# A change to a kernel

A Trainium2 kernel in raw Bass. Each change is traced through the code before it is run; then its result is given, and at the end why.

## The inputs

From the reference program:

~~~python
kernel_name = 'mk_xattn_ffn_d1_seqx_r4_3314e6'
~~~

The reference program's inputs, by name, type and shape:

~~~text
x: float32 [4, 512, 256]
ctx_1024: float32 [4, 1024, 256]
L0_xattn_cos: float32 [1024, 32]
L0_xattn_sin: float32 [1024, 32]
L0_xattn_ln_lat_g: float32 [256]
L0_xattn_ln_lat_b: float32 [256]
L0_xattn_ln_ctx_g: float32 [256]
L0_xattn_ln_ctx_b: float32 [256]
L0_xattn_Wq: float32 [256, 1024]
L0_xattn_Wkv: float32 [256, 2048]
L0_xattn_Wo: float32 [1024, 256]
L0_xattn_bo: float32 [256]
L0_ffn_expert_sel: float32 [16, 256]
L0_ffn_keys: float32 [16, 256, 128]
L0_ffn_values: float32 [16, 128, 256]
~~~

## The kernel

This version passes the check below. Parts that the changes do not touch are left out, as marked.

~~~python
from contextlib import ExitStack
import concourse.bass as bass
from concourse import mybir
F32 = mybir.dt.float32
F32R = mybir.dt.float32r
ALU = mybir.AluOpType
ACT = mybir.ActivationFunctionType
P = 128
DMA = 16
B, NQ, D = 4, 512, 256
S = 1024
HEADS, DH = 16, 64
INNER = HEADS * DH
KT = D // P
PAIRS = HEADS // 2
NPAIR = B * PAIRS
STEPS = 8
ALL = B * NQ
EXPERTS, HID = 16, 128
CHUNKS = ALL // 512
PER = 512 // P
# ... lines 22 to 27 stand in the diff
TILES = B * S // P
EPS = 1e-5
# ... lines 30 to 35 stand in the diff
def wait(eng, sem, value):
    if isinstance(value, int) and value <= 0:
        return
    eng.wait_ge(sem, value)
# ... lines 40 to 43 left out
def shared_state(nc, st):
    def sb(name, shape, dt=F32):
        return st.enter_context(nc.sbuf_tensor(name, shape, dt))
    def sem(name):
        return st.enter_context(nc.semaphore(name))
    sh = Shared()
    sh.yT = sb("yT", [P, 2, ALL])
    sh.ident = sb("ident", [P, P])
    sh.x2_head = sb("x2_head", [P, PER, D])
    sh.xT_hi = sb("xT_hi", [P, 2, KT, NQ], F32R)
    sh.xT_lo = sb("xT_lo", [P, 2, KT, NQ], F32R)
# ... lines 55 to 60 left out
    sh.o_raw = sb("o_raw", [P, NQ])
    sh.den = sb("den", [P, NQ])
# ... lines 63 to 69 left out
    sh.w_raw = sb("w_raw", [P, 4 * D])
    sh.job_ps = [st.enter_context(nc.psum_tensor(f"job_ps{i}", [P, 512], F32)) for i in range(2)]
# ... lines 72 to 96 left out
def product(pe, out, terms, start=True, stop=True):
    for i, (lhsT, rhs) in enumerate(terms):
        mm = pe.matmul(out, lhsT, rhs, start=start and i == 0, stop=stop and i == len(terms) - 1)
    return mm
def project_y(pe, sh, n, mt, bank, w_hi, w_lo, par, at=WO_AT):
# ... lines 102 to 138 left out
def add_y(dve, sh, n, mt, bank, bias=None):
    wait(dve, sh.y_projected, 2 * n + 1 + mt)
    wait(dve, sh.y_added, 2 * n - 1 + mt)
    at = n // PAIRS * NQ
# ... lines 143 to 163 left out
def store_gates(sp, sh, sel_dram, c):
    wait(sp, sh.gate_ready, 2 * c + 2)
# ... lines 166 to 172 stand in the diff
        def sb(name, shape, dt=F32):
            return st.enter_context(nc.sbuf_tensor(name, shape, dt))
        def psum(name, shape):
            return st.enter_context(nc.psum_tensor(name, shape, F32))
        def sem(name):
            return st.enter_context(nc.semaphore(name))
        yT, ident, job_ps, x2_head = sh.yT, sh.ident, sh.job_ps, sh.x2_head
        xT_hi, xT_lo, ctxT_hi, ctxT_lo = sh.xT_hi, sh.xT_lo, sh.wide_hi, sh.wide_lo
        o_raw, den, k32, w_raw = sh.o_raw, sh.den, sh.k32, sh.w_raw
# ... lines 182 to 185 left out
        sin_sb = sb("sin_sb", [P, S])
        col_sb = sb("col_sb", [P, 10])
        ctx_raw = [sb(f"ctx_raw{i}", [P, D]) for i in range(2)]
        x_raw = sb("x_raw", [P, D])
        bn_c = sb("bn_c", [P, 6])
        bn_x = sb("bn_x", [P, 6])
        mv_c = [sb(f"mv_c{i}", [P, 2]) for i in range(2)]
# ... lines 193 to 199 stand in the diff
        ctx_n = sb("ctx_n", [P, D])
# ... lines 201 to 206 stand in the diff
        rstd_h = sb("rstd_h", [P, PER])
        w_hi = [sb("w_hi0", [P, WC], F32R), sh.w_hi1]
        w_lo = [sb("w_lo0", [P, WC], F32R), sh.w_lo1]
        wv_raw = sb("wv_raw", [P, KT * DUO])
        wv_hi = [sb(f"wv_hi{i}", [P, KT * DUO], F32R) for i in range(2)]
# ... lines 212 to 215 left out
        q_hi = [sb(f"q_hi{i}", [P, NQ], F32R) for i in range(2)]
        q_lo = [sb(f"q_lo{i}", [P, NQ], F32R) for i in range(2)]
        sh.o_hi = [sb("o_hi0", [P, NQ], F32R), sh.o_hi1]
        sh.o_lo = [sb("o_lo0", [P, NQ], F32R), sh.o_lo1]
        v_sb = [sb(f"v_sb{i}", [P, STEPS * DUO]) for i in range(2)]
# ... lines 221 to 223 left out
        score_ps = [psum(f"score_ps{i}", [P, 2, NQ]) for i in range(2)]
        o_ps = psum("o_ps", [P, NQ])
        side_ps = psum("side_ps", [P, NQ])
        consts_loaded = sem("consts_loaded")
        ident_zero = sem("ident_zero")
        sin_signed = sem("sin_signed")
        ones_ready = sem("ones_ready")
        cols_loaded = sem("cols_loaded")
# ... lines 232 to 237 stand in the diff
        power_ready = sem("power_ready")
        rstd_ready = sem("rstd_ready")
        normed = sem("normed")
        turned = sem("turned")
        affine_done = sem("affine_done")
        tile_hi = sem("tile_hi")
        tile_split = sem("tile_split")
        w_loaded = sem("w_loaded")
        w_hi_done = sem("w_hi_done")
        w_stored = sem("w_stored")
        w_fetched = sem("w_fetched")
        wv_loaded = sem("wv_loaded")
        wv_hi_done = sem("wv_hi_done")
        wv_split = sem("wv_split")
# ... lines 252 to 254 left out
        k_evac = sem("k_evac")
# ... lines 256 to 263 left out
        q_hi_done = sem("q_hi_done")
        q_split = sem("q_split")
        v_projected = sem("v_projected")
        v_stored = sem("v_stored")
# ... lines 268 to 281 left out
        head_rstd = sem("head_rstd")
# ... lines 283 to 288 left out
        g_lat, b_lat, g_ctx, b_ctx, bo = (col_sb[:, 2 * i:2 * i + 2] for i in range(5))
        def w_part(w, which, k):
            at = (which * KT + k) * P
            return w[:, at:at + P]
# ... lines 293 to 316 stand in the diff
        @block.sync
# ... lines 318 to 327 stand in the diff
                for which, src, off in ((0, Wq, 0), (1, Wkv, 0)):
                    at = which * KT * P
                    sp.dma_start(w_raw[:, at:at + KT * P].rearrange("c (k n) -> c k n", k=KT),
                                 src[:, w * P + off:(w + 1) * P + off].rearrange("(k c) n -> c k n", k=KT)
# ... lines 332 to 334 left out
            def load_v_weights(j):
                wait(sp, wv_split, j)
                sp.dma_start(wv_raw[:].rearrange("c (k n) -> c k n", k=KT),
                             Wkv[:, INNER + j * DUO:INNER + (j + 1) * DUO].rearrange("(k c) n -> c k n", k=KT)
                             ).then_inc(wv_loaded, DMA)
# ... lines 340 to 358 left out
            def swap_half(half):
                sp.wait_ge(k_evac, half + 1)
                for q in range(4):
                    a, b = 32 * q, 32 * (q ^ 1)
                    sp.dma_start(k_half(k_swap, half)[a:a + 32, :], k_half(k32, half)[b:b + 32, :]
                                 ).then_inc(half_swapped[half], DMA)
# ... lines 365 to 369 left out
                    sp.dma_start(k_swap[a:a + 32, :], k32[b:b + 32, :]).then_inc(k_swapped, DMA)
            def load_keys(lot):
# ... lines 372 to 400 stand in the diff
            store_v_pack(1)
            load_v_weights(2)
            def iteration(n):
                p = n + 1
                if p < NPAIR:
                    swap_k(p)
# ... lines 407 to 413 stand in the diff
                if n > 0:
                    turn_den(sp, sh, n - 1)
                if n + 3 < PAIRS:
# ... lines 417 to 454 left out
        def _(pool):
            pool.memset(ident[:], 0.0).then_inc(ident_zero, 1)
            pool.wait_ge(ident_zero, 1)
            pool.affine_select(out=ident[:], in_=ident[:], compare_op=ALU.not_equal, fill=1.0, base=0,
                               pattern=[[-1, P]], channel_multiplier=1).then_inc(ident_ready, 1)
            def rstd(t):
# ... lines 461 to 474 stand in the diff
                pool.tensor_copy(ctx_at(ctxT_hi, t), ctx_t32[:]).then_inc(tile_hi, 1)
                if has_x(t):
                    pool.tensor_copy(x_at(xT_hi, t), x_t32[:]).then_inc(tile_hi, 1)
                pool.wait_ge(tile_hi, blocks(t + 1))
                pool.tensor_tensor(ctx_at(ctxT_lo, t), ctx_t32[:], ctx_at(ctxT_hi, t),
                                   ALU.subtract).then_inc(tile_split, 1)
                if has_x(t):
                    pool.tensor_tensor(x_at(xT_lo, t), x_t32[:], x_at(xT_hi, t), ALU.subtract).then_inc(tile_split, 1)
            def split_weights(w):
                par = w % 2
                pool.wait_ge(w_loaded, 3 * DMA * (w + 1))
# ... lines 486 to 492 stand in the diff
                pool.tensor_tensor(w_lo[par][:], w_raw[:, 0:WC], w_hi[par][:], ALU.subtract).then_inc(w_split, 1)
            def split_v_weights(j):
                par = j % 2
# ... lines 496 to 502 stand in the diff
            def rope_times(p):
                pool.wait_ge(k_swapped, 4 * DMA * p)
                pool.tensor_tensor(k_swap[:], k_swap[:], sin_sb[:], ALU.mult).then_inc(k_times, 1)
            def rope_first(half):
                pool.wait_ge(half_swapped[half], 4 * DMA)
                part = k_half(k_swap, half)
# ... lines 509 to 515 stand in the diff
                    pool.tensor_scalar(x_nh[i], x2_head[:, i, :], mv_h[:, i, 0:1], rstd_h[:, i:i + 1],
                                       ALU.subtract, ALU.mult).then_inc(head_normed, 1)
            def split_keys(lot):
                pool.wait_ge(key_hi_done, lot + 1)
                pool.tensor_tensor(lot_part(ctxT_lo, lot), key_raw[lot][:], lot_part(ctxT_hi, lot),
                                   ALU.subtract).then_inc(sh.key_split, 1)
            for slot in range(2):
                pool.memset(var_sb[slot][:], 1.0).then_inc(power_ready, 1)
# ... lines 524 to 543 stand in the diff
                    rstd(t)
                if p < NPAIR:
                    rope_times(p)
                if n + 2 < PAIRS:
# ... lines 548 to 560 left out
        def _(pe):
            def split_terms(par, which, rhs_hi, rhs_lo):
                terms = []
                for k in range(KT):
                    hi, lo = w_part(w_hi[par], which, k), w_part(w_lo[par], which, k)
                    terms += [(hi, rhs_hi(k)), (hi, rhs_lo(k)), (lo, rhs_hi(k))]
                return terms
            def ctx_cols(t, p, half):
                return lambda k: t[:, p // PAIRS % 2, k, half * 512:(half + 1) * 512]
            def x_cols(t, p):
                return lambda k: t[:, p // PAIRS % 2, k, :]
            def turn_tile(t, bank, c_n, x_rows_):
                for k in range(KT):
                    tr = pe.transpose(bank[:, k * P:(k + 1) * P], c_n[:, k * P:(k + 1) * P], ident[:])
                if has_x(t):
                    for k in range(KT):
                        tr = pe.transpose(bank[:, D + k * P:D + (k + 1) * P], x_rows_[:, k * P:(k + 1) * P], ident[:])
                tr.then_inc(turned, 1)
# ... lines 579 to 583 left out
            def k_product(p, half):
                product(pe, job_ps[half][:], split_terms(p % 2, 1, ctx_cols(ctxT_hi, p, half),
                                                         ctx_cols(ctxT_lo, p, half))).then_inc(k_projected, 1)
# ... lines 587 to 593 stand in the diff
                elif FIRST_TILES + n <= TILES:
                    wait(pe, affine_done, blocks(FIRST_TILES + n))
                elif n in (25, 26):
                    pe.wait_ge(head_added, n - 24)
                elif n in (27, 28):
                    pe.wait_ge(head_split, n - 26)
                elif n == 29:
# ... lines 601 to 607 stand in the diff
                for i in range(2):
                    tile = 2 * j // PAIRS * STEPS + 2 * (f % FILLS) + i
                    terms = []
                    for k in range(KT):
                        c_hi, c_lo = ctx_at(ctxT_hi, tile)[:, k, :], ctx_at(ctxT_lo, tile)[:, k, :]
                        hi, lo = (w[par][:, k * DUO:(k + 1) * DUO] for w in (wv_hi, wv_lo))
                        terms += [(c_hi, hi), (c_hi, lo), (c_lo, hi)]
                    mm = product(pe, bank[:, i * DUO:(i + 1) * DUO], terms)
                mm.then_inc(v_projected, 1)
            def project_v(n, half):
# ... lines 618 to 624 stand in the diff
                        pe.wait_ge(wv_fetched, 2 * DMA * (j - DUOS + 1))
                else:
                    pe.wait_ge(q_split, n + 2)
                v_product(j, FILLS + 2 * n + half)
            def scores(n, s):
                g, par = STEPS * n + s, n % 2
                if s == 0:
# ... lines 632 to 638 stand in the diff
                terms = [(k_hi, q_hi), (k_lo, q_hi), (k_hi, q_lo)]
                for i, (k, q) in enumerate(terms):
                    for h in range(2):
                        rows = slice(DH * h, DH * h + DH)
# ... lines 643 to 656 left out
            def denominators(n, part):
# ... lines 658 to 662 left out
                for e in range(2):
                    for h in range(2):
                        at = DH * h + QUAD * e
# ... lines 666 to 675 stand in the diff
                        tr = pe.transpose(job_ps[1][:, i * D + mt * P:i * D + (mt + 1) * P],
                                          yT[:, mt, (t + i) * P:(t + i + 1) * P], ident[:])
                tr.then_inc(head_turned, 1)
            def head_turn_x(t):
                pe.wait_ge(head_normed, t + 2)
                for k in range(KT):
                    for i in range(2):
                        tr = pe.transpose(job_ps[1][:, (k * 2 + i) * P:(k * 2 + i + 1) * P],
# ... lines 684 to 709 stand in the diff
                for m in range(MACROS):
                    scores(n, 2 * m)
                    scores(n, 2 * m + 1)
# ... lines 713 to 718 stand in the diff
                    if m == 1 and n + 2 < NPAIR:
# ... lines 720 to 761 left out
        def _(act):
            def affine(t, bank, c_to, x_to):
                for k in range(KT):
                    a = act.activation(c_to[:, k, :], bank[:, k * P:(k + 1) * P], ACT.Identity,
                                       bias=b_ctx[:, k:k + 1], scale=g_ctx[:, k:k + 1])
                a.then_inc(affine_done, 1)
                if has_x(t):
                    for k in range(KT):
# ... lines 770 to 784 stand in the diff
                    act.wait_ge(k_split, p + 1)
                act.copy(k_half(k32, half), job_ps[half][:]).then_inc(k_evac, 1)
# ... lines 787 to 798 stand in the diff
                act.copy(k_hi[p % 2][:], k32[:]).then_inc(k_hi_done, 1)
# ... lines 800 to 812 left out
            def round_weights(w):
                act.wait_ge(w_loaded, 3 * DMA * (w + 1))
                act.copy(w_hi[w % 2][:], w_raw[:, 0:WC]).then_inc(w_hi_done, 2)
            def round_v_weights(j):
                act.wait_ge(wv_loaded, DMA * (j + 1))
                act.copy(wv_hi[j % 2][:], wv_raw[:]).then_inc(wv_hi_done, 1)
# ... lines 819 to 850 stand in the diff
                act.copy(xT_hi[:, 0, :, t * P:(t + 2) * P],
                         job_ps[1][:].rearrange("p (k n) -> p k n", k=KT)).then_inc(head_hi, 1)
            def round_keys(lot):
                act.wait_ge(q_projected, 3 * PAIRS if lot < 2 else NPAIR)
                act.wait_ge(keys_loaded, DMA * min(lot + 1, 2) if lot < 2 else 4 * DMA)
                act.copy(lot_part(ctxT_hi, lot), key_raw[lot][:]).then_inc(key_hi_done, 1)
            def iteration(n):
                p, t, j = n + 1, n + FIRST_TILES, n // 2 + 1
# ... lines 859 to 864 stand in the diff
                        if p < NPAIR:
                            evac_k(p, 0)
                            evac_k(p, 1)
                        if n > 0:
                            evac_o(n - 1)
                    if m == 1:
                        if p < NPAIR:
                            round_q(p)
                        if n + 2 < NPAIR:
                            store_v(j, FILLS + 2 * n)
                    if m == 2:
# ... lines 876 to 882 stand in the diff
                            head_round(2 * (n - 26))
                        if n == 28:
                            exp_gate(act, sh, 0, job_ps[1])
# ... lines 886 to 894 left out
            round_o(act, act.copy, sh, NPAIR - 2, 0)
            evac_o(NPAIR - 1)
        @block.vector
# ... lines 898 to 911 stand in the diff
                    dve.bn_stats(bn_x[:], x_rows).then_inc(bn_done, 1)
                dve.wait_ge(bn_done, blocks(t + 1))
                dve.tensor_copy(carry_dve[:], bn_c[:, 0:1])
                dve.bn_aggr(mv_c[slot][:], bn_c[:]).then_inc(aggregated, 1)
# ... lines 916 to 938 stand in the diff
            def split_v_weights(j):
                dve.wait_ge(wv_hi_done, j + 1)
                dve.tensor_tensor(wv_lo[j % 2][:], wv_raw[:], wv_hi[j % 2][:], ALU.subtract).then_inc(wv_split, 1)
# ... lines 942 to 948 stand in the diff
                dve.tensor_tensor(k32[:], k32[:], cos_sb[:], ALU.mult).then_inc(k_times, 1)
# ... lines 950 to 955 left out
            def rope_first(half):
                dve.wait_ge(k_evac, half + 1)
                dve.wait_ge(half_swapped[half], 4 * DMA)
                part = k_half(k32, half)
                dve.tensor_tensor(part, part, k_half(cos_sb, half), ALU.mult).then_inc(half_times[half], 1)
                dve.wait_ge(half_times[half], 2)
                dve.tensor_tensor(part, part, k_half(k_swap, half), ALU.add).then_inc(k_roped, 1)
            def split_k_first(half):
                dve.wait_ge(k_hi_done, half + 1)
                dve.tensor_tensor(k_half(k_lo[0], half), k_half(k32, half), k_half(k_hi[0], half),
                                  ALU.subtract).then_inc(k_split, 1)
# ... lines 967 to 971 left out
            def sum_up(n, m):
                dve.wait_ge(clipped, STEPS * n + 2 * m + 2)
                wait(dve, den_ready, 2 * n - 1 + m // 2)
# ... lines 975 to 1002 stand in the diff
            dve.memset(raw(sh.sel_hi), 0.0).then_inc(sel_zero, 1)
# ... lines 1004 to 1035 left out
            def iteration(n):
                p, t = n + 1, n + FIRST_TILES
                for m in range(MACROS):
# ... lines 1039 to 1047 left out
                    if m == 0:
# ... lines 1049 to 1051 left out
                            split_o(dve, sh, n - 2, n % 2)
                        if n == 29:
# ... lines 1054 to 1060 stand in the diff
                        if n >= 2:
                            add_y(dve, sh, n - 2, 0, side_ps, bo)
# ... lines 1063 to 1084 left out
def ffn_phase(nc, sh, x, values, sel_dram, inv_dram, out):
    with ExitStack() as st:
        def sb(name, shape, dt=F32):
            return st.enter_context(nc.sbuf_tensor(name, shape, dt))
        def psum(name, shape):
            return st.enter_context(nc.psum_tensor(name, shape, F32))
        def sem(name):
            return st.enter_context(nc.semaphore(name))
# ... lines 1093 to 1095 left out
        GROUP = 4
        FIRST_SHIFT = 2
        EVAC_AT, LOGITS_AT, TURN_OUT_AT, LAST_Y_AT = FLAG, 9, 12, 14
        yT, ident, turn_ps = sh.yT, sh.ident, sh.job_ps
        xT_hi, xT_lo, key_hi, key_lo = sh.xT_hi, sh.xT_lo, sh.wide_hi, sh.wide_lo
# ... lines 1101 to 1109 left out
        rstd = [sb(f"rstd2{i}", [P, 1]) for i in range(2)]
        power = sb("power2", [P, 1])
# ... lines 1112 to 1135 left out
        rstd_ready = sem("rstd_ready2")
        normed = sem("normed2")
# ... lines 1138 to 1381 left out
            def normalize(t, slot):
                wait(dve, rstd_ready, t + 1)
                wait(dve, x_turned, t - 1)
                row = x2[:, bass.ds(t + PER, 1), :].rearrange("p a d -> p (a d)")
                dve.tensor_scalar(x_n[slot][:], row, mv[slot][:, 0:1], rstd[slot][:],
                                  ALU.subtract, ALU.mult).then_inc(normed, 1)
# ... lines 1388 to 1464 left out
    cols = np.concatenate([np.asarray(v).reshape(KT, P) for v in vectors], axis=0).T
# ... lines 1466 to 1490 left out
~~~

## The check

Each version is built for the chip and then run in the instruction-level simulator with its race detector on. The run must end, and the outputs must be finite and agree with the reference within bounds. A version can fail by a data race, a semaphore race, a deadlock, NaN or inf, wrong values, a read of memory that it has not written, or a refusal by the build. The simulator fills memory that was never written with NaN and refuses most reads of bytes that still belong to an earlier tile.

## Change 1, to the kernel above

~~~diff
--- before.py
+++ after.py
@@ -22,6 +22,7 @@
 WC = 2 * KT * P + D
 WO_AT = 2 * KT * P
 WO_LAG = 3
+LATE_X = 11
 DUO = 2 * P
 DUOS = PAIRS // 2
 FILLS = 4
@@ -30,6 +31,7 @@
 CLIP_HI = 59874.141715197816
 CLIP_LO = 1.670170079024566e-05
 FIRST_TILES = 10
+FIRST_DUOS = FIRST_TILES // 2
 MACROS = STEPS // 2
 QUAD = 32
 RING = 4
@@ -166,7 +168,8 @@
     dst = sel_dram[bass.ds(c, 1), :, :].rearrange("a e n -> (a e) n")
     sp.dma_start(dst, sh.gate[:]).then_inc(sh.gate_stored, DMA)
 def blocks(t):
-    return t + (t + 1) // 2
+    u = t - FIRST_TILES
+    return u + (u + 1) // 2 + (1 if t > LATE_X else 0)
 def attention_phase(nc, sh, x, ctx_in, cosT, sinT, cols, Wq, Wkv, Wo, selT, keys, values, sel_dram, packs, v_packs,
                     inv_dram):
     with ExitStack() as st:
@@ -193,7 +196,7 @@
         mv_x = sb("mv_x", [P, 2])
         var_sb = [sb(f"var_sb{i}", [P, 2]) for i in range(2)]
         rstd_sb = [sb(f"rstd_sb{i}", [P, 2]) for i in range(2)]
-        power = sb("power", [P, 2])
+        power = sb("power", [P, 4])
         carry_pool = sb("carry_pool", [P, 2])
         carry_dve = sb("carry_dve", [P, 1])
         carry_act = sb("carry_act", [P, 1])
@@ -201,6 +204,10 @@
         x_n = sb("x_n", [P, D])
         ctx_t32 = sb("ctx_t32", [P, KT, P])
         x_t32 = sb("x_t32", [P, KT, P])
+        first_bn = [sb(f"first_bn{i}", [P, 4, 6]) for i in range(2)]
+        first_mv = [sb(f"first_mv{i}", [P, 4, 2]) for i in range(2)]
+        first_var = [sb(f"first_var{i}", [P, 4]) for i in range(2)]
+        first_rstd = [sb(f"first_rstd{i}", [P, 4]) for i in range(2)]
         bn_h = sb("bn_h", [P, PER, 6])
         mv_h = sb("mv_h", [P, PER, 2])
         var_h = sb("var_h", [P, PER])
@@ -232,6 +239,15 @@
         rows_loaded = [sem(f"rows_loaded{i}") for i in range(3)]
         ctx_loaded = [sem(f"ctx_loaded{i}") for i in range(2)]
         x_loaded = sem("x_loaded")
+        first_bn_done = sem("first_bn_done")
+        first_aggregated = sem("first_aggregated")
+        first_stats = sem("first_stats")
+        first_rstd_ready = sem("first_rstd_ready")
+        first_normed = sem("first_normed")
+        first_turned = sem("first_turned")
+        first_affine = sem("first_affine")
+        first_hi = sem("first_hi")
+        first_split = sem("first_split")
         bn_done = sem("bn_done")
         stats_ready = sem("stats_ready")
         aggregated = sem("aggregated")
@@ -293,24 +309,37 @@
         x_nh = [ctx_n[:], ctx_raw[0][:], ctx_raw[1][:], ctx_t32[:].rearrange("p k n -> p (k n)")]
         rows_c = [p_[:].rearrange("p j (i d) -> p (j i) d", d=D) for p_ in probs[:2]]
         rows_x = p_sum[0][:].rearrange("p j (i d) -> p (j i) d", d=D)
-        first_cn = [x2_head[:, i, :] for i in range(2)]
-        first_xn = [den[:, i * D:(i + 1) * D] for i in range(2)]
-        first_ct = [x2_head[:, 2 + i, :].rearrange("p (k n) -> p k n", k=KT) for i in range(2)]
-        first_xt = [o_raw[:, i * D:(i + 1) * D].rearrange("p (k n) -> p k n", k=KT) for i in range(2)]
+        first_cn = [x2_head[:, 2 * i:2 * i + 2, :] for i in range(2)]
+        first_xn = [t[:].rearrange("p (i d) -> p i d", d=D) for t in (den, o_raw)]
+        first_ct = [yT[:, 0, i * NQ:(i + 1) * NQ].rearrange("p (k n) -> p k n", k=KT) for i in range(2)]
+        first_xt = [yT[:, 1, i * NQ:(i + 1) * NQ].rearrange("p (k n) -> p k n", k=KT) for i in range(2)]
         key_raw = [w_raw, w_raw, k_swap, cos_sb]
         def lot_part(t, lot):
             return t[:, lot // 2, lot % 2, :]
         def ctx_at(t, tile):
             return t[:, tile // STEPS % 2, :, tile % STEPS * P:(tile % STEPS + 1) * P]
+        def x_index(tile):
+            return STEPS // 2 if tile == LATE_X else tile // 2
         def x_at(t, tile):
-            i = tile % STEPS // 2
-            return t[:, tile // STEPS % 2, :, i * P:(i + 1) * P]
+            i = x_index(tile)
+            return t[:, i // PER % 2, :, i % PER * P:(i % PER + 1) * P]
         def has_x(tile):
-            return tile % 2 == 0
+            return tile % 2 == 0 or tile == LATE_X
+        def duo_x(d):
+            return d < PER // 2
+        def duo_cols(t, d):
+            at = 2 * d % STEPS * P
+            return t[:, 2 * d // STEPS % 2, :, at:at + DUO]
+        def duo_banks(d):
+            if d < 2:
+                return score_ps[d][:, 0, :], score_ps[d][:, 1, :]
+            return (o_ps if d == 2 else side_ps)[:], None
         def fill_bank(f):
+            if f < 2:
+                return score_ps[1][:, f, :]
             if f < FILLS:
-                return (o_ps, side_ps)[f % 2]
-            return job_ps[1 - f % 2]
+                return (o_ps, side_ps)[f % 2][:]
+            return job_ps[1 - f % 2][:]
         def k_half(t, half):
             return t[:, half * 512:(half + 1) * 512]
         block = st.enter_context(nc.Block())
@@ -318,10 +347,11 @@
         def _(sp):
             def load_tile(t):
                 if t >= FIRST_TILES:
-                    sp.wait_ge(normed, blocks(t - 1))
+                    sp.wait_ge(first_normed, FIRST_DUOS)
+                    wait(sp, normed, blocks(t if t in (LATE_X, LATE_X + 1) else t - 1))
                 sp.dma_start(ctx_raw[t % 2][:], ctx_in[t * P:(t + 1) * P, :]).then_inc(ctx_loaded[t % 2], DMA)
-                if has_x(t):
-                    i = t // 2
+                if t >= FIRST_TILES and has_x(t):
+                    i = x_index(t)
                     sp.dma_start(x_raw[:], x[i * P:(i + 1) * P, :]).then_inc(x_loaded, DMA)
             def load_weights(w):
                 wait(sp, w_split, w)
@@ -372,29 +402,30 @@
                 k, e = lot // 2, 8 * (lot % 2)
                 sp.dma_start(key_raw[lot][:].rearrange("p (e h) -> p e h", h=HID),
                              keys[e:e + 8, k * P:(k + 1) * P, :].rearrange("e d h -> d e h")).then_inc(keys_loaded, DMA)
-            sp.dma_start(rows_c[0][:, 0, :], ctx_in[0:P, :]).then_inc(rows_loaded[0], DMA)
-            sp.dma_start(rows_x[:, 0, :], x[0:P, :]).then_inc(rows_loaded[0], DMA)
-            sp.dma_start(col_sb[:], cols).then_inc(cols_loaded, DMA)
-            sp.dma_start(rows_c[0][:, 1:4, :], ctx_in[P:4 * P, :].rearrange("(t p) d -> p t d", p=P)
-                         ).then_inc(rows_loaded[1], DMA)
-            sp.dma_start(rows_x[:, 1:4, :], x[P:4 * P, :].rearrange("(t p) d -> p t d", p=P)
-                         ).then_inc(rows_loaded[1], DMA)
+            for i in range(2):
+                two = slice(2 * i, 2 * i + 2)
+                sp.dma_start(rows_c[0][:, two, :], ctx_in[2 * i * P:(2 * i + 2) * P, :].rearrange("(t p) d -> p t d", p=P)
+                             ).then_inc(rows_loaded[i], DMA)
+                sp.dma_start(rows_x[:, two, :], x[2 * i * P:(2 * i + 2) * P, :].rearrange("(t p) d -> p t d", p=P)
+                             ).then_inc(rows_loaded[i], DMA)
+                if i == 0:
+                    sp.dma_start(col_sb[:], cols).then_inc(cols_loaded, DMA)
             load_weights(0)
-            load_v_weights(0)
             sp.dma_start(rows_c[1], ctx_in[4 * P:8 * P, :].rearrange("(t p) d -> p t d", p=P)
                          ).then_inc(rows_loaded[2], DMA)
+            load_v_weights(0)
             for q in range(4):
                 rows = slice(32 * q, 32 * q + 32)
                 sp.dma_start(cos_sb[rows, :], cosT).then_inc(consts_loaded, DMA)
                 sp.dma_start(sin_sb[rows, :], sinT).then_inc(consts_loaded, DMA)
             load_tile(8)
             load_tile(9)
+            swap_half(0)
             load_weights(1)
             load_v_weights(1)
-            swap_half(0)
-            swap_half(1)
             store_pack(0)
             store_v_pack(0)
+            swap_half(1)
             load_tile(FIRST_TILES)
             load_weights(2)
             store_pack(1)
@@ -407,7 +438,7 @@
                 if n + FIRST_TILES + 1 < TILES:
                     load_tile(n + FIRST_TILES + 1)
                 if n == 1:
-                    sp.wait_ge(tile_split, blocks(FIRST_TILES))
+                    sp.wait_ge(first_turned, FIRST_DUOS)
                     sp.dma_start(x2_head[:], x[0:512, :].rearrange("(t p) d -> p t d", p=P)).then_inc(head_loaded, DMA)
                     for k in range(KT):
                         sp.dma_start(sh.sel_w[:, k, :], selT[k * P:(k + 1) * P, :]).then_inc(head_loaded, DMA)
@@ -461,14 +492,20 @@
                 slot = t % 2
                 pool.wait_ge(stats_ready, blocks(t + 1))
                 wait(pool, normed, blocks(t - 1))
-                pool.tensor_tensor(rstd_sb[slot][:], var_sb[slot][:], power[:], ALU.pow).then_inc(rstd_ready, 1)
-            def split_first(t):
-                pool.wait_ge(tile_hi, blocks(t + 1))
-                pool.tensor_tensor(ctx_at(ctxT_lo, t), first_ct[t % 2], ctx_at(ctxT_hi, t),
-                                   ALU.subtract).then_inc(tile_split, 1)
-                if has_x(t):
-                    pool.tensor_tensor(x_at(xT_lo, t), first_xt[t // 2 % 2], x_at(xT_hi, t),
-                                       ALU.subtract).then_inc(tile_split, 1)
+                pool.tensor_tensor(rstd_sb[slot][:], var_sb[slot][:], power[:, 0:2], ALU.pow).then_inc(rstd_ready, 1)
+            def rstd_first(d):
+                pool.wait_ge(first_stats, d + 1)
+                wait(pool, first_normed, d - 1)
+                w = 4 if duo_x(d) else 2
+                pool.tensor_tensor(first_rstd[d % 2][:, 0:w], first_var[d % 2][:, 0:w], power[:, 0:w],
+                                   ALU.pow).then_inc(first_rstd_ready, 1)
+            def split_first(d):
+                pool.wait_ge(first_hi, d + 1)
+                last = pool.tensor_tensor(duo_cols(ctxT_lo, d), first_ct[d % 2], duo_cols(ctxT_hi, d), ALU.subtract)
+                if duo_x(d):
+                    last = pool.tensor_tensor(xT_lo[:, 0, :, d * DUO:(d + 1) * DUO], first_xt[d % 2],
+                                            xT_hi[:, 0, :, d * DUO:(d + 1) * DUO], ALU.subtract)
+                last.then_inc(first_split, 1)
             def split_tile(t):
                 pool.wait_ge(affine_done, blocks(t + 1))
                 wait(pool, q_projected, PAIRS * (t // STEPS - 1))
@@ -486,7 +523,7 @@
                 pool.wait_ge(q_projected, w - 1)
                 wait(pool, y_projected, 2 * (w - WO_LAG - 1))
                 pool.wait_ge(w_stored, 2 * DMA * (w - 1))
-                pool.tensor_tensor(carry_pool[:], power[:], power[:], ALU.add)
+                pool.tensor_tensor(carry_pool[:], power[:, 0:2], power[:, 0:2], ALU.add)
                 pool.tensor_copy(w_hi[par][:, 0:WC // 2], w_raw[:, 0:WC // 2]).then_inc(w_hi_done, 1)
                 pool.tensor_copy(w_hi[par][:, WC // 2:], w_raw[:, WC // 2:WC]).then_inc(w_hi_done, 1)
                 pool.wait_ge(w_hi_done, 2 * (w + 1))
@@ -496,7 +533,7 @@
                 pool.wait_ge(wv_loaded, DMA * (j + 1))
                 pool.wait_ge(v_projected, FILLS * (j - 1))
                 pool.wait_ge(wv_stored, 2 * DMA * (j - 1))
-                pool.tensor_tensor(carry_pool[:], power[:], power[:], ALU.add)
+                pool.tensor_tensor(carry_pool[:], power[:, 0:2], power[:, 0:2], ALU.add)
                 pool.tensor_copy(wv_hi[par][:], wv_raw[:]).then_inc(wv_hi_done, 1)
                 pool.wait_ge(wv_hi_done, j + 1)
                 pool.tensor_tensor(wv_lo[par][:], wv_raw[:], wv_hi[par][:], ALU.subtract).then_inc(wv_split, 1)
@@ -509,7 +546,7 @@
                 pool.tensor_tensor(part, part, k_half(sin_sb, half), ALU.mult).then_inc(half_times[half], 1)
             def head_norm(t):
                 pool.wait_ge(head_stats, t + 2)
-                pool.tensor_tensor(rstd_h[:, t:t + 2], var_h[:, t:t + 2], power[:], ALU.pow).then_inc(head_rstd, 1)
+                pool.tensor_tensor(rstd_h[:, t:t + 2], var_h[:, t:t + 2], power[:, 0:2], ALU.pow).then_inc(head_rstd, 1)
                 pool.wait_ge(head_rstd, t // 2 + 1)
                 pool.wait_ge(tile_split, blocks(TILES))
                 for i in (t, t + 1):
@@ -524,20 +561,19 @@
             pool.memset(power[:], -0.5).then_inc(power_ready, 1)
             pool.wait_ge(power_ready, 3)
             pool.memset(ones[:], 1.0).then_inc(ones_ready, 1)
-            for t in range(STEPS):
-                rstd(t)
-                if t >= 2:
-                    split_first(t - 2)
-                if t == 6:
-                    pool.wait_ge(sin_signed, 2)
-                    rope_first(0)
-            split_first(STEPS - 2)
-            rstd(STEPS)
-            split_first(STEPS - 1)
-            rstd(STEPS + 1)
+            rstd_first(0)
+            rstd_first(1)
+            split_first(0)
+            rstd_first(2)
+            split_first(1)
+            rstd_first(3)
+            split_first(2)
+            split_first(3)
+            pool.wait_ge(sin_signed, 2)
+            rope_first(0)
+            rstd_first(4)
             rope_first(1)
-            split_first(STEPS)
-            split_first(STEPS + 1)
+            split_first(4)
             def iteration(n):
                 t, p = n + FIRST_TILES, n + 1
                 if t < TILES:
@@ -587,7 +623,9 @@
             def project_k(p, half):
                 n = p - 1
                 if half == 0:
-                    pe.wait_ge(tile_split, blocks(STEPS * (p // PAIRS + 1)))
+                    pe.wait_ge(first_split, FIRST_DUOS if p >= PAIRS else STEPS // 2)
+                    if p >= PAIRS:
+                        pe.wait_ge(tile_split, blocks(STEPS * (p // PAIRS + 1)))
                     pack_ready(p)
                     if p // 2 <= DUOS * B - 1:
                         pe.wait_ge(v_stored, min(FILLS + 2 * n, FILLS * NPAIR // 2))
@@ -601,7 +639,7 @@
                     pe.wait_ge(sh.gate_exp, 1)
                 k_product(p, half)
             def q_product(p):
-                product(pe, job_ps[0][:], split_terms(p % 2, 0, x_cols(xT_hi, p), x_cols(xT_lo, p))
+                product(pe, job_ps[1 if p == 0 else 0][:], split_terms(p % 2, 0, x_cols(xT_hi, p), x_cols(xT_lo, p))
                         ).then_inc(q_projected, 1)
             def v_product(j, f):
                 par, bank = j % 2, fill_bank(f)
@@ -618,7 +656,9 @@
                 j = n // 2 + 1
                 if half == 0:
                     pe.wait_ge(k_evac, 2 * n + 4)
-                    pe.wait_ge(tile_split, blocks(STEPS * (2 * j // PAIRS + 1)))
+                    if j >= DUOS:
+                        pe.wait_ge(first_split, FIRST_DUOS)
+                        pe.wait_ge(tile_split, blocks(STEPS * (2 * j // PAIRS + 1)))
                     if j < DUOS:
                         pe.wait_ge(wv_split, j + 1)
                     else:
@@ -632,7 +672,7 @@
                     pe.wait_ge(k_split, n + 2 if n > 0 else 1)
                     pe.wait_ge(q_split, n + 1)
                 if n == 0 and s == 1:
-                    pe.wait_ge(affine_done, blocks(FIRST_TILES))
+                    pe.wait_ge(v_stored, 2)
                 if n == 0 and s == STEPS // 2:
                     pe.wait_ge(k_split, 2)
                 wait(pe, exp_done, g - 1)
@@ -666,10 +706,16 @@
                         mm = pe.matmul(side_ps[at:at + QUAD, :], ones[:], p_sum[2 * part + e][:, h, :],
                                        start=(part == 0), stop=(part == 1))
                 mm.then_inc(den_ready, 1)
-            def turn_first(t):
-                pe.wait_ge(normed, blocks(t + 1))
-                wait(pe, affine_done, blocks(t - 1))
-                turn_tile(t, score_ps[t // STEPS][:, t % 2, :], first_cn[t % 2], first_xn[t // 2 % 2])
+            def turn_first(d):
+                pe.wait_ge(first_normed, d + 1)
+                c_bank, x_bank = duo_banks(d)
+                for bank, rows in ((c_bank, first_cn[d % 2]), (x_bank, first_xn[d % 2])):
+                    if bank is not None:
+                        for k in range(KT):
+                            for i in range(2):
+                                tr = pe.transpose(bank[:, (2 * k + i) * P:(2 * k + i + 1) * P],
+                                                  rows[:, i, k * P:(k + 1) * P], ident[:])
+                tr.then_inc(first_turned, 1)
             def head_turn_y(t):
                 for i in range(2):
                     for mt in range(2):
@@ -684,26 +730,24 @@
                                           x_nh[t + i][:, k * P:(k + 1) * P], ident[:])
                 tr.then_inc(head_x_turned, 1)
             pe.wait_ge(ident_ready, 1)
-            for t in range(5):
-                turn_first(t)
-            pe.wait_ge(tile_split, blocks(4))
+            turn_first(0)
+            turn_first(1)
+            turn_first(2)
+            pe.wait_ge(first_split, 1)
+            pe.wait_ge(wv_split, 1)
+            pe.wait_ge(first_affine, 2)
+            v_product(0, 0)
+            pe.wait_ge(first_split, 2)
             pe.wait_ge(w_split, 1)
             k_product(0, 0)
-            turn_first(5)
-            pe.wait_ge(wv_split, 1)
-            v_product(0, 0)
-            turn_first(6)
+            q_product(0)
+            turn_first(3)
             v_product(0, 1)
-            turn_first(7)
-            pe.wait_ge(tile_split, blocks(8))
+            pe.wait_ge(first_split, 4)
+            pe.wait_ge(q_split, 1)
             k_product(0, 1)
-            pe.wait_ge(k_evac, 1)
-            q_product(0)
-            turn_first(STEPS)
-            pe.wait_ge(v_stored, 1)
             v_product(0, 2)
-            turn_first(STEPS + 1)
-            pe.wait_ge(v_stored, 2)
+            pe.wait_ge(first_affine, 4)
             v_product(0, 3)
             def iteration(n):
                 p, t = n + 1, n + FIRST_TILES
@@ -713,6 +757,9 @@
                     if m == 0 and p < NPAIR:
                         project_k(p, 0)
                         project_k(p, 1)
+                    if n == 0 and m == 1:
+                        pe.wait_ge(v_stored, FILLS)
+                        turn_first(FIRST_DUOS - 1)
                     if m == 1 and p < NPAIR:
                         pe.wait_ge(k_evac, 2 * p + 1)
                         q_product(p)
@@ -770,15 +817,23 @@
                         a = act.activation(x_to[:, k, :], bank[:, D + k * P:D + (k + 1) * P], ACT.Identity,
                                            bias=b_lat[:, k:k + 1], scale=g_lat[:, k:k + 1])
                     a.then_inc(affine_done, 1)
-            def affine_first(t):
-                act.wait_ge(turned, t + 1)
-                wait(act, tile_split, blocks(t - 1))
-                c_to, x_to = first_ct[t % 2], first_xt[t // 2 % 2]
-                affine(t, score_ps[t // STEPS][:, t % 2, :], c_to, x_to)
-                act.wait_ge(affine_done, blocks(t + 1))
-                act.copy(ctx_at(ctxT_hi, t), c_to).then_inc(tile_hi, 1)
-                if has_x(t):
-                    act.copy(x_at(xT_hi, t), x_to).then_inc(tile_hi, 1)
+            def affine_first(d):
+                act.wait_ge(first_turned, d + 1)
+                wait(act, first_split, d - 1)
+                c_bank, x_bank = duo_banks(d)
+                for k in range(KT):
+                    last = act.activation(first_ct[d % 2][:, k, :], c_bank[:, k * DUO:(k + 1) * DUO], ACT.Identity,
+                                          bias=b_ctx[:, k:k + 1], scale=g_ctx[:, k:k + 1])
+                if duo_x(d):
+                    for k in range(KT):
+                        last = act.activation(first_xt[d % 2][:, k, :], x_bank[:, k * DUO:(k + 1) * DUO], ACT.Identity,
+                                              bias=b_lat[:, k:k + 1], scale=g_lat[:, k:k + 1])
+                last.then_inc(first_affine, 1)
+                act.wait_ge(first_affine, d + 1)
+                last = act.copy(duo_cols(ctxT_hi, d), first_ct[d % 2])
+                if duo_x(d):
+                    last = act.copy(xT_hi[:, 0, :, d * DUO:(d + 1) * DUO], first_xt[d % 2])
+                last.then_inc(first_hi, 1)
             def evac_k(p, half):
                 act.wait_ge(k_projected, 2 * p + 1 + half)
                 if p > 0:
@@ -787,12 +842,12 @@
             def round_q(p):
                 act.wait_ge(q_projected, p + 1)
                 wait(act, scores_ready, STEPS * (p - 1))
-                act.copy(q_hi[p % 2][:], job_ps[0][:]).then_inc(q_hi_done, 1)
+                act.copy(q_hi[p % 2][:], job_ps[1 if p == 0 else 0][:]).then_inc(q_hi_done, 1)
             def store_v(j, f):
                 act.wait_ge(v_projected, f + 1)
                 wait(act, pv_done, STEPS * 2 * (j - 1))
                 at = f % FILLS * 512
-                act.copy(v_sb[j % 2][:, at:at + 512], fill_bank(f)[:]).then_inc(v_stored, 1)
+                act.copy(v_sb[j % 2][:, at:at + 512], fill_bank(f)).then_inc(v_stored, 1)
             def round_k(p):
                 act.wait_ge(k_roped, p + 2)
                 wait(act, scores_ready, STEPS * (p - 1))
@@ -819,32 +874,22 @@
             act.wait_ge(power_ready, 3)
             act.activation(carry_act[:], power[:, 0:1], ACT.Exp)
             act.wait_ge(cols_loaded, DMA)
-            affine_first(0)
-            affine_first(1)
-            round_weights(0)
-            affine_first(2)
-            affine_first(3)
-            round_v_weights(0)
-            affine_first(4)
-            evac_k(0, 0)
-            affine_first(5)
-            store_v(0, 0)
             def round_k_first(half):
                 act.wait_ge(k_roped, half + 1)
                 act.copy(k_half(k_hi[0], half), k_half(k32, half)).then_inc(k_hi_done, 1)
-            affine_first(6)
+            affine_first(0)
+            affine_first(1)
+            affine_first(2)
+            store_v(0, 0)
+            evac_k(0, 0)
+            round_q(0)
+            affine_first(3)
             store_v(0, 1)
+            evac_k(0, 1)
             round_k_first(0)
-            affine_first(7)
-            evac_k(0, 1)
-            round_q(0)
-            affine_first(STEPS)
             store_v(0, 2)
+            store_v(0, 3)
             round_weights(1)
-            store_v(0, 3)
-            affine_first(STEPS + 1)
-            round_k_first(1)
-            round_v_weights(1)
             def head_round(t):
                 act.wait_ge(q_projected, 3 * PAIRS)
                 act.wait_ge(head_x_turned, t // 2 + 1)
@@ -859,6 +904,11 @@
                 for m in range(MACROS):
                     exp(n, 2 * m)
                     exp(n, 2 * m + 1)
+                    if n == 0 and m == 0:
+                        round_v_weights(1)
+                        round_k_first(1)
+                    if n == 0 and m == 1:
+                        affine_first(FIRST_DUOS - 1)
                     if m == 0:
                         if n >= 2:
                             round_o(act, act.copy, sh, n - 2, n % 2)
@@ -876,7 +926,7 @@
                         if p < NPAIR:
                             round_k(p)
                         if t < TILES:
-                            act.wait_ge(turned, t + 1)
+                            act.wait_ge(turned, t - FIRST_TILES + 1)
                             wait(act, tile_split, blocks(t))
                             affine(t, job_ps[1], ctx_t32, x_t32)
                         if n in (26, 27):
@@ -898,14 +948,10 @@
         def _(dve):
             def stats(t):
                 slot = t % 2
-                if t < STEPS:
-                    dve.wait_ge(rows_loaded[0 if t == 0 else 1 if t < 4 else 2], DMA if t >= 4 else 2 * DMA)
-                    c_rows, x_rows = rows_c[t // 4][:, t % 4, :], rows_x[:, t // 2, :]
-                else:
-                    dve.wait_ge(ctx_loaded[slot], DMA * ((t - STEPS) // 2 + 1))
-                    if has_x(t):
-                        dve.wait_ge(x_loaded, DMA * ((t - STEPS) // 2 + 1))
-                    c_rows, x_rows = ctx_raw[slot][:], x_raw[:]
+                dve.wait_ge(ctx_loaded[slot], DMA * ((t - STEPS) // 2 + 1))
+                if has_x(t):
+                    dve.wait_ge(x_loaded, DMA * (blocks(t) - (t - FIRST_TILES) + 1))
+                c_rows, x_rows = ctx_raw[slot][:], x_raw[:]
                 wait(dve, aggregated, blocks(t))
                 dve.bn_stats(bn_c[:], c_rows).then_inc(bn_done, 1)
                 if has_x(t):
@@ -916,23 +962,71 @@
                 if has_x(t):
                     dve.bn_aggr(mv_x[:], bn_x[:]).then_inc(aggregated, 1)
                 dve.wait_ge(aggregated, blocks(t + 1))
-                wait(dve, rstd_ready, t - 1)
+                wait(dve, rstd_ready, t - FIRST_TILES - 1)
                 dve.tensor_scalar(var_sb[slot][:, 0:1], mv_c[slot][:, 1:2], EPS, None, ALU.add).then_inc(stats_ready, 1)
                 if has_x(t):
                     dve.tensor_scalar(var_sb[slot][:, 1:2], mv_x[:, 1:2], 1.0 + EPS, EPS * EPS,
                                       ALU.mult, ALU.add).then_inc(stats_ready, 1)
             def normalize(t, c_to, x_to):
-                dve.wait_ge(rstd_ready, t + 1)
+                dve.wait_ge(rstd_ready, t - FIRST_TILES + 1)
                 slot = t % 2
-                if t < STEPS:
-                    c_rows, x_rows = rows_c[t // 4][:, t % 4, :], rows_x[:, t // 2, :]
-                else:
-                    c_rows, x_rows = ctx_raw[slot][:], x_raw[:]
+                c_rows, x_rows = ctx_raw[slot][:], x_raw[:]
                 dve.tensor_scalar(c_to, c_rows, mv_c[slot][:, 0:1], rstd_sb[slot][:, 0:1],
                                   ALU.subtract, ALU.mult).then_inc(normed, 1)
                 if has_x(t):
                     dve.tensor_scalar(x_to, x_rows, mv_x[:, 0:1], rstd_sb[slot][:, 1:2],
                                       ALU.subtract, ALU.mult).then_inc(normed, 1)
+            def duo_rows(d):
+                if d < FIRST_DUOS - 1:
+                    return [rows_c[d // 2][:, 2 * d % 4 + i, :] for i in range(2)]
+                return [t[:] for t in ctx_raw]
+            def stats_first(d):
+                slot, width = d % 2, 4 if duo_x(d) else 2
+                if d < 2:
+                    dve.wait_ge(rows_loaded[d], 2 * DMA)
+                elif d < FIRST_DUOS - 1:
+                    dve.wait_ge(rows_loaded[2], DMA)
+                else:
+                    for i in range(2):
+                        dve.wait_ge(ctx_loaded[i], DMA)
+                rows = duo_rows(d)
+                if duo_x(d):
+                    rows = rows + [rows_x[:, 2 * d + i, :] for i in range(2)]
+                for i in range(width):
+                    last = dve.bn_stats(first_bn[slot][:, i, :], rows[i])
+                last.then_inc(first_bn_done, 1)
+                dve.wait_ge(first_bn_done, d + 1)
+                for i in range(width):
+                    last = dve.bn_aggr(first_mv[slot][:, i, :], first_bn[slot][:, i, :])
+                last.then_inc(first_aggregated, 1)
+                dve.wait_ge(first_aggregated, d + 1)
+                wait(dve, first_rstd_ready, d - 1)
+                last = dve.tensor_scalar(first_var[slot][:, 0:2], first_mv[slot][:, 0:2, 1], EPS, None, ALU.add)
+                if duo_x(d):
+                    last = dve.tensor_scalar(first_var[slot][:, 2:4], first_mv[slot][:, 2:4, 1], 1.0 + EPS, EPS * EPS,
+                                             ALU.mult, ALU.add)
+                last.then_inc(first_stats, 1)
+            def normalize_first(d):
+                slot = d % 2
+                dve.wait_ge(first_rstd_ready, d + 1)
+                wait(dve, first_turned, d - 1)
+                for i, rows in enumerate(duo_rows(d)):
+                    last = dve.tensor_scalar(first_cn[slot][:, i, :], rows, first_mv[slot][:, i, 0:1],
+                                             first_rstd[slot][:, i:i + 1], ALU.subtract, ALU.mult)
+                if duo_x(d):
+                    for i in range(2):
+                        last = dve.tensor_scalar(first_xn[slot][:, i, :], rows_x[:, 2 * d + i, :],
+                                                 first_mv[slot][:, 2 + i, 0:1], first_rstd[slot][:, 2 + i:3 + i],
+                                                 ALU.subtract, ALU.mult)
+                last.then_inc(first_normed, 1)
+            def round_weights():
+                dve.wait_ge(w_loaded, 3 * DMA)
+                dve.tensor_copy(w_hi[0][:], w_raw[:, 0:WC]).then_inc(w_hi_done, 2)
+                split_weights(0)
+            def round_v_weights():
+                dve.wait_ge(wv_loaded, DMA)
+                dve.tensor_copy(wv_hi[0][:], wv_raw[:]).then_inc(wv_hi_done, 1)
+                split_v_weights(0)
             def split_weights(w):
                 dve.wait_ge(w_hi_done, 2 * (w + 1))
                 dve.tensor_tensor(w_lo[w % 2][:], w_raw[:, 0:WC], w_hi[w % 2][:], ALU.subtract).then_inc(w_split, 1)
@@ -942,7 +1036,7 @@
             def split_q(p):
                 dve.wait_ge(q_hi_done, p + 1)
                 wait(dve, scores_ready, STEPS * (p - 1))
-                dve.tensor_tensor(q_lo[p % 2][:], job_ps[0][:], q_hi[p % 2][:], ALU.subtract).then_inc(q_split, 1)
+                dve.tensor_tensor(q_lo[p % 2][:], job_ps[1 if p == 0 else 0][:], q_hi[p % 2][:], ALU.subtract).then_inc(q_split, 1)
             def rope_times(p):
                 dve.wait_ge(k_evac, 2 * p + 2)
                 dve.wait_ge(k_swapped, 4 * DMA * p)
@@ -975,28 +1069,26 @@
                 first, second = (probs[(2 * m + j) % RING][:] for j in range(2))
                 dve.tensor_tensor(p_sum[m][:], first, second, ALU.add).then_inc(summed_up, 1)
             dve.wait_ge(power_ready, 3)
-            stats(0)
-            for t in range(FIRST_TILES):
-                if t + 1 < FIRST_TILES:
-                    stats(t + 1)
-                wait(dve, turned, t - 1)
-                normalize(t, first_cn[t % 2], first_xn[t // 2 % 2])
-                if t == 2:
-                    split_weights(0)
-                if t == 4:
-                    split_v_weights(0)
-                if t == 5:
-                    dve.wait_ge(consts_loaded, 8 * DMA)
-                    for q in (0, 2):
-                        rows = slice(32 * q, 32 * q + 32)
-                        dve.tensor_scalar(sin_sb[rows, :], sin_sb[rows, :], -1.0, None, ALU.mult).then_inc(sin_signed, 1)
-                if t == 6:
-                    rope_first(0)
-                if t == 7:
-                    split_k_first(0)
-                if t == 8:
-                    split_q(0)
-                    rope_first(1)
+            stats_first(0)
+            normalize_first(0)
+            stats_first(1)
+            normalize_first(1)
+            stats_first(2)
+            round_weights()
+            normalize_first(2)
+            stats_first(3)
+            round_v_weights()
+            normalize_first(3)
+            dve.wait_ge(consts_loaded, 8 * DMA)
+            for q in (0, 2):
+                rows = slice(32 * q, 32 * q + 32)
+                dve.tensor_scalar(sin_sb[rows, :], sin_sb[rows, :], -1.0, None, ALU.mult).then_inc(sin_signed, 1)
+            split_q(0)
+            stats_first(4)
+            rope_first(0)
+            split_k_first(0)
+            normalize_first(4)
+            rope_first(1)
             split_weights(1)
             split_k_first(1)
             split_v_weights(1)
@@ -1054,7 +1146,7 @@
                             invert_gate(dve, sh, 0, 0)
                     if m == 1:
                         if t < TILES:
-                            dve.wait_ge(turned, t)
+                            wait(dve, turned, t - FIRST_TILES)
                             normalize(t, ctx_n[:], x_n[:])
                         if n > 0:
                             invert_den(dve, sh, n - 1)
~~~

### Trace

1. Hunks in order.
 - Constants: LATE_X = 11 and FIRST_DUOS = 5. `blocks` is rebased to tile 10 and counts one extra block after tile 11.
 - Buffers and semaphores: `power` becomes [P,4]; first_bn/mv/var/rstd are added in two slots each; nine `first_*` semaphores are added.
 - Views: first_cn in x2_head, first_xn in den and o_raw, first_ct and first_xt in yT. The x_index, duo_banks and fill_bank maps are new or changed.
 - SP: load_tile waits and the order of the first loads.
 - Pool: rstd_first, split_first, `power` slices, new prologue.
 - PE: waits of project_k, project_v and scores; q_product(0) to job_ps[1]; turn_first per duo; new prologue; turn_first(4) inside iteration 0.
 - ACT: affine_first per duo, new prologue, affine_first(4) in iteration 0.
 - DVE: stats_first, normalize_first, round_weights and round_v_weights, new prologue.

2. Counting. From tile 10 on, x is carried by 10, 11, 12, 14, ... 30. blocks(10)=0, blocks(11)=1+1=2, blocks(12)=2+1+1=4, blocks(13)=3+2+1=6, blocks(14)=4+2+1=7, blocks(32)=22+11+1=34. These equal the increments per tile. x_loaded: t=10 gives 0-0+1=1, t=11 gives 2-1+1=2, t=12 gives 4-2+1=3, t=14 gives 7-4+1=4. x indices are 5, 4, 6, 7, then 8..15; 0..3 come from rows_x. Each x row block is loaded once.

3. x_raw and mv_x now serve three consecutive tiles. Can a load land early? load_tile(11) waits normed >= blocks(11)=2 and load_tile(12) waits 4, so every reader of x_raw is finished; load_tile(14) waits blocks(13)=6. For mv_x, stats(11) must follow normalize(10) on DVE. The place of stats in the iteration is left out. If it stood before normalize(t-1), the SP wait would hang; old tile timing (load one iteration ahead, normalize at m == 1) does not demand that.

4. SBUF aliases. first_cn slots are reused at d-2 after `wait(dve, first_turned, d - 1)`. SP overwrites x2_head at n = 1 after first_turned >= 5, the last PE read. first_ct is overwritten after `wait(act, first_split, d - 1)`. yT gets its first add_y at n = 2. The last alias reader is Pool's split_first(4); rstd(10) follows it on Pool, and normalize(10) waits on that rstd before any add_y. A later Pool instruction finishing on all cores covers earlier shares of each core, so only-last increments hold there too.

5. Statistics. first_var[slot] is rewritten after `wait(dve, first_rstd_ready, d - 1)`: d=2 needs 1, d=4 needs 3. first_rstd is rewritten after first_normed >= d-1. bn_aggr waits first_bn_done and the scalar reads wait first_aggregated, which the Trainium skill's VectorE page requires, since the DRAIN does not make a same-engine read-after-write safe. DVE is strict FIFO, so the last bn_stats' increment covers the earlier ones. `first_mv[:, 0:2, 1]` is a [P,2] strided view matching first_var[:, 0:2]. The duo-4 rows are in ctx_raw; both ctx_loaded are waited, and load_tile(10) waits first_normed >= 5 before overwriting.

6. PSUM, prologue. Duo 0 uses score_ps[0], duo 1 score_ps[1], duo 2 o_ps, duo 3 side_ps. v_product(0,0) writes score_ps[1][:,0] after first_affine >= 2, so ACT has left it. v_product(0,1) writes the other bank, already read by affine_first(1). q_product(0) writes job_ps[1]; k_product(0,1) reuses it after q_split >= 1, the last reader. v_product(0,2) uses o_ps after first_split >= 4, which implies affine_first(2). v_product(0,3) uses side_ps after first_affine >= 4. scores(0,0) overwrites score_ps[0], long read; scores(0,1) waits v_stored >= 2.

7. project_k(1,·) rewrites job_ps[0] and job_ps[1]. The old affine_done wait is now `blocks(10)` = 0, a no-op. Is evac_k(0,1) still ordered? project_k(1,0) waits v_stored >= 4, and ACT runs evac_k(0,1) before store_v(0,3). Closed.

8. Operand readiness. v_product(0,0) reads tiles 0,1 (first_split 1). k_product(0,0) reads tiles 0..3 and q reads x tiles 0..3 (first_split 2). The second half needs 4. Duo 4 is needed only for batch 1, and there `first_split, FIRST_DUOS` is waited. w_hi[0] and w_lo[0]: DVE copies after w_loaded, then split_weights(0) waits w_hi_done 2; the next increments come from ACT only after SP's w_split 1 and a new load, so the increments are ordered. wv_hi_done behaves the same way.

9. Deadlock, by engine.
 - DVE: normalize(2) needs rstd 2, behind split_first(0), behind ACT affine 0. normalize(3) needs rstd 3, behind split_first(1).
 - PE: wv_split 1 comes after stats_first(3), which does not need PE past turn 1. turn_first(3) follows q_product(0).
 - ACT: round_q(0) precedes affine_first(3).
 - Pool: split_first(3) needs affine 3, then sin_signed 2, which DVE raises after normalize(3). split_q(0) comes after sin_signed and needs only round_q(0).
 - SP: swap_half(0) waits k_evac 1. rope_first(0) gets swap and sine. swap_half(1) comes after load_weights(1) and load_v_weights(1), which need only the first splits.

10. Entering the loop. DVE split_k_first(1) waits k_hi_done 2, and ACT raises that after exp(0,1). That needs scores(0,0) and (0,1), whose waits are k_split 1, q_split 1 and v_stored 2. ACT reaches round_v_weights(1) with wv_loaded 2*DMA posted. evac_k(1,0) waits k_split 2, which DVE then raises. No ring.

11. Pool sits in split_first(4) until affine_first(4), which follows exp(0,3) and PE's turn_first(4). turn_first(4) needs v_stored 4 and first_normed 5, raised by DVE before its loop. The printed Pool iteration holds rstd, rope and weight work, so no printed line on the path needs Pool earlier. normalize(10) waits for it and then frees SP. This path moves.

12. side_ps after turn_first(4): denominators(0, 0) writes it, while affine_first(4) reads it. Can they overlap? The `act.wait_ge(first_affine, d + 1)` in affine_first keeps exp(0,4) behind the read, so from scores(0,6), which waits exp_done >= 5, PE is ordered after it. A denominators call at m == 2 would need another line, such as the PE turn of tile 10 waiting on normed, which also lies behind affine_first(4). The call lines are left out; no printed line shows an overlap.

13. Later tiles. x_at for tile 11 is [:,1,:,0:128] and for tile 10 [:,1,:,128:256]. For tile 16 it is buffer 0, behind q_projected >= 8. ACT waits turned >= t-9 and DVE waits turned >= t-10, matching the fresh `turned`. x_t32 is held by tile_split >= blocks(t). Names and shapes are legal; growth is a few hundred bytes.

14. Weighing. No fault follows from printed lines. The riskiest new access is the side_ps transpose of duo 4: v_stored >= FILLS closes it in front, and the wait inside affine_first with exp_done closes it behind. What remains is hidden placement of the denominators and of stats, a race or a hang in that order of likelihood. The forecast is a pass.

Verdict before the run: it passes the check (chance of passing: 75 in 100).

### Result

The version passed the check. It also gave the right result on a Trainium2 chip.

## Why change 1 passed

A near version deadlocked:

~~~text
DeadlockException: Deadlock detected!
simulate(): machine quiescent with 20 timeline(s) still parked — deadlock:
  core 0 I-117: parked on SemWait { wait: SyncWait { sync_type: semaphore, id: 149, ant_name: Some("normed"), wait_mode: sem_ge_imm, wait_value: Some(2), wait_reg: None }, receive_overhead_ns: 0 }
  core 0 I-1501: parked on SemWait { wait: SyncWait { sync_type: semaphore, id: 149, ant_name: Some("normed"), wait_mode: sem_ge_imm, wait_value: Some(2), wait_reg: None }, receive_overhead_ns: 12 }
[cut]
~~~

From that version to this one:

~~~diff
--- before.py
+++ after.py
@@ -963,5 +963,5 @@
                     dve.bn_aggr(mv_x[:], bn_x[:]).then_inc(aggregated, 1)
                 dve.wait_ge(aggregated, blocks(t + 1))
-                wait(dve, rstd_ready, t - 1)
+                wait(dve, rstd_ready, t - FIRST_TILES - 1)
                 dve.tensor_scalar(var_sb[slot][:, 0:1], mv_c[slot][:, 1:2], EPS, None, ALU.add).then_inc(stats_ready, 1)
                 if has_x(t):
@@ -969,5 +969,5 @@
                                       ALU.mult, ALU.add).then_inc(stats_ready, 1)
             def normalize(t, c_to, x_to):
-                dve.wait_ge(rstd_ready, t + 1)
+                dve.wait_ge(rstd_ready, t - FIRST_TILES + 1)
                 slot = t % 2
                 c_rows, x_rows = ctx_raw[slot][:], x_raw[:]
~~~

The change moves tiles 0 to 9 onto `first_rstd_ready`, so `rstd_ready` starts at 0 when tile 10 comes. Every count on it must be rebased. `rstd(t)` adds one per tile; tile 10 brings it to 1.

The passing lines match. `wait(dve, rstd_ready, t - FIRST_TILES - 1)` is skipped at t = 10 and 11 and asks 1 at t = 12, which is `rstd(10)`, the last reader of that `var_sb` slot. `dve.wait_ge(rstd_ready, t - FIRST_TILES + 1)` asks 1 at t = 10.

The near version kept the absolute counts. `stats(10)` waits for 9 before it raises `stats_ready`, while Pool's `rstd(10)` needs `stats_ready` at `blocks(11)` = 2. Neither can move. Had that wait been met, `normalize(10)` would still ask for 11. In the kernel before the change, tiles 0 to 9 supplied ten increments of `rstd_ready`, so 9 was met.

The message shows two waits on `normed` for 2. Only `normalize(10)` brings `normed` to 2. One is likely `load_tile(11)`, which waits `blocks(11)` = 2; the other is likely the turn of tile 10. The stuck wait on `rstd_ready` is not in the printed part. The deciding rule, that a wait must not exceed the increments that can precede it, comes from the code.

The trace in hindsight. The forecast was right. Step 2, which recounted the rebased `blocks`, and step 13, which checked the rebased `turned` waits, carried it. The gap is `rstd_ready`: the trace tests `first_rstd_ready` in step 5 but nowhere recounts the two later waits whose absolute counts the near version kept, and step 14 names the `side_ps` transpose as the riskiest access.

Steps 3 and 12 rested on left-out lines, the place of `stats` and the call of `denominators`. The pass settles both for the simulator: no hang and no reported overlap. The right result on the chip agrees but does not prove that the accesses are ordered there.

To carry over. When a change moves the first trips of a loop onto new semaphores, recount every remaining wait on the old ones from zero, those written as a bare `t + 1` or `t - 1` as well as those that go through a shared counting helper.
